# A change to a kernel

A Trainium2 kernel in Tile for eight cores. Each change is traced through the code before it is run; then its result is given, and at the end why.

## The inputs

From the reference program:

~~~python
kernel_name = 'mk_flamingo_gated_d1_seqx_r2_437b8b'
~~~

The reference program's inputs, by name, type and shape, before any split over the cores:

~~~text
x: bfloat16 [8, 1024, 512]
ctx_768: bfloat16 [8, 1024, 384]
g_xattn: bfloat16 [1]
g_ffn: bfloat16 [1]
L0_xattn_Wq: bfloat16 [512, 512]
L0_xattn_Wk: bfloat16 [384, 512]
L0_xattn_Wv: bfloat16 [384, 512]
L0_xattn_Wo: bfloat16 [512, 512]
L0_xattn_bo: bfloat16 [512]
L0_ffn_Wq: bfloat16 [512, 512]
L0_ffn_bq: bfloat16 [512]
L0_ffn_Wk: bfloat16 [512, 512]
L0_ffn_bk: bfloat16 [512]
L0_ffn_Wv: bfloat16 [512, 512]
L0_ffn_bv: bfloat16 [512]
L0_ffn_Wp: bfloat16 [512, 512]
L0_ffn_bp: bfloat16 [512]
L0_ffn_Wr: bfloat16 [15, 512]
L0_ffn_br: bfloat16 [15]
L0_ffn_Ws: bfloat16 [2, 512]
L0_ffn_bs: bfloat16 [2]
L0_ffn_temperature: bfloat16 [16, 1, 1]
L0_ffn_query_embedding: bfloat16 [16, 1, 32]
~~~

## The kernel

This version passes the check below. Parts that the changes do not touch are left out, as marked.

~~~python
from concourse import bass, mybir
from concourse.masks import make_identity
BF = mybir.dt.bfloat16
F32 = mybir.dt.float32
I32 = mybir.dt.int32
AF = mybir.ActivationFunctionType
ALU = mybir.AluOpType
AX = mybir.AxisListType
GROUPS = [list(range(8))]
LN_EPS = 1e-5
F_SHIFT = -28.0
R_LO = 1e-30
# ... lines 13 to 16 left out
def exact_path(tc, ins, out):
    nc = tc.nc
    V, S, T, G, SP = nc.vector, nc.scalar, nc.tensor, nc.gpsimd, nc.sync
    gd = nc.dram_tensor("gath_exact", [8, 128, 4096], BF)
    def bcast(ap, p=128):
        return ap.unsqueeze(0).to_broadcast([p] + list(ap.shape))
    with tc.sbuf_pool(name="ec", bufs=1) as ec, tc.sbuf_pool(name="ew", bufs=2) as ew, \
            tc.psum_pool(name="es", bufs=2) as es, tc.psum_pool(name="et", bufs=1) as et, \
            tc.psum_pool(name="em", bufs=2) as em:
        def load(nm, shape, src, tag=None):
# ... lines 27 to 33 left out
        x_sb = load("e_x", [128, 8, 512], ins["x"][0].rearrange("(t p) d -> p t d", p=128))
        c_sb = load("e_c", [128, 8, 384], ins["ctx_768"][0].rearrange("(t p) d -> p t d", p=128))
        ident = ec.tile([128, 128], BF, name="e_id")
        make_identity(nc, ident[:])
        nhalf = ec.tile([128, 16], F32, name="e_nh")
        V.memset(nhalf[:], -0.5)
        g2 = ec.tile([128, 2], BF, name="e_g2")
        SP.dma_start(out=g2[:, 0:1], in_=bcast(ins["g_xattn"][:]))
        SP.dma_start(out=g2[:, 1:2], in_=bcast(ins["g_ffn"][:]))
# ... lines 43 to 54 left out
        def tpose(dst, srcs, p=128):
# ... lines 56 to 62 left out
        def norm_T(dst, src):
            for t in range(8):
                st = ew.tile([128, 6], F32, name="e_st")
                mv = ew.tile([128, 2], F32, name="e_mv")
                V.bn_stats(st[:], src[:, t, :])
                V.bn_aggr(mv[:], st[:])
                rs = ew.tile([128, 1], F32, name="e_rs")
                G.tensor_scalar(rs[:], mv[:, 1:2], 1.0, LN_EPS, op0=ALU.mult, op1=ALU.add)
                G.tensor_tensor(rs[:], rs[:], nhalf[:, 0:1], op=ALU.pow)
                xn = ew.tile([128, 512], BF, name="e_xn")
# ... lines 73 to 88 left out
        def attend(dst, qT, kT, v, nh, hd, scale):
            for t in range(8):
                for h in range(nh):
                    r0, ct = (h * hd) % 128, (h * hd) // 128
# ... lines 93 to 108 left out
                    V.tensor_scalar(dst[:, t, h * hd:(h + 1) * hd], o[:, 0:hd], sm[:], None, op0=ALU.mult)
        cT = ec.tile([128, 3, 1024], BF, name="e_cT")
        xT = ec.tile([128, 4, 1024], BF, name="e_xT")
        qT = ec.tile([128, 4, 1024], BF, name="e_qT")
        kT = ec.tile([128, 4, 1024], BF, name="e_kT")
        v = ec.tile([128, 8, 512], BF, name="e_v")
        o = ec.tile([128, 8, 512], BF, name="e_o")
        x2 = ec.tile([128, 8, 512], F32, name="e_x2")
        rows_T(cT, c_sb, 3)
        norm_T(xT, x_sb)
        cols(qT, load_w("L0_xattn_Wq", 4), 4, xT)
        cols(kT, load_w("L0_xattn_Wk", 3), 3, cT)
        rows(cT, load_w("L0_xattn_Wv", 3), 3, lambda t, p: V.tensor_copy(v[:, t, :], p[:]))
        attend(o, qT, kT, v, 8, 64, 64 ** -0.5)
        rows_T(xT, o, 4)
        bo = load_b("L0_xattn_bo", ins["L0_xattn_bo"][:], 512)
        def add_x(t, p):
            V.tensor_tensor(x2[:, t, :], p[:], bo[:], op=ALU.add)
            V.scalar_tensor_tensor(x2[:, t, :], x2[:, t, :], tg[:, 0:1], x_sb[:, t, :], op0=ALU.mult, op1=ALU.add)
        rows(xT, load_w("L0_xattn_Wo", 4), 4, add_x)
        norm_T(xT, x2)
        def load_wT(nm):
            w = load_w(nm, 4)
            wT = ec.tile([128, 4, 512], BF, name="e_wT", tag="wT")
            for it in range(4):
                tpose(wT[:, it, :].rearrange("p (a o) -> p a o", a=4), [w[:, a, it * 128:(it + 1) * 128] for a in range(4)])
            return wT
        bias = {n: load_b(f"L0_ffn_{n}", ins[f"L0_ffn_{n}"][:], 512) for n in ("bq", "bk", "bv", "bp")}
        qe = load_b("L0_ffn_query_embedding", ins["L0_ffn_query_embedding"][:, 0, :].flatten(), 512)
        def heads(ap):
            return ap.rearrange("p (h d) -> p h d", d=32)
        def q_row(t, p):
            q = ew.tile([128, 512], F32, name="e_q")
            V.tensor_tensor(q[:], p[:], bias["bq"][:], op=ALU.add)
            sq = ew.tile([128, 512], F32, name="e_sq")
            V.tensor_tensor(sq[:], q[:], q[:], op=ALU.mult)
            n = ew.tile([128, 16], F32, name="e_n")
            V.tensor_reduce(n[:], heads(sq[:]), axis=AX.X, op=ALU.add)
            G.tensor_tensor(n[:], n[:], nhalf[:], op=ALU.pow)
            V.tensor_tensor(heads(q[:]), heads(q[:]), n[:].unsqueeze(2).to_broadcast([128, 16, 32]), op=ALU.mult)
            V.tensor_tensor(o[:, t, :], q[:], qe[:], op=ALU.add)
        rows(xT, load_wT("L0_ffn_Wq"), 4, q_row)
        rows_T(qT, o, 4)
        def k_row(t, p):
            q = ew.tile([128, 512], F32, name="e_q")
            V.tensor_tensor(q[:], p[:], bias["bk"][:], op=ALU.add)
            V.tensor_tensor(heads(o[:, t, :]), heads(q[:]), sp[:].unsqueeze(2).to_broadcast([128, 16, 32]), op=ALU.mult)
        rows(xT, load_wT("L0_ffn_Wk"), 4, k_row)
        rows_T(kT, o, 4)
        rows(xT, load_wT("L0_ffn_Wv"), 4, lambda t, p: V.tensor_tensor(v[:, t, :], p[:], bias["bv"][:], op=ALU.add))
        attend(o, qT, kT, v, 16, 32, 1.0)
        rows_T(xT, o, 4)
        wrs = ec.tile([17, 512], BF, name="e_wrs")
        SP.dma_start(out=wrs[0:15, :], in_=ins["L0_ffn_Wr"][:, :])
        SP.dma_start(out=wrs[15:17, :], in_=ins["L0_ffn_Ws"][:, :])
        brs = ec.tile([128, 17], BF, name="e_brs")
        SP.dma_start(out=brs[:, 0:15], in_=bcast(ins["L0_ffn_br"][:]))
        SP.dma_start(out=brs[:, 15:17], in_=bcast(ins["L0_ffn_bs"][:]))
# ... lines 167 to 169 left out
        def gate(t, p):
# ... lines 171 to 177 left out
            V.tensor_scalar(e[:, 0:15], l[:, 0:15], m8[:, 0:1], None, op0=ALU.subtract)
            V.tensor_scalar(e[:, 15:18], m8[:, 0:3], m8[:, 0:1], None, op0=ALU.subtract)
            V.tensor_scalar(e[:, 18:20], l[:, 15:17], m2[:], None, op0=ALU.subtract)
            S.activation(e[:], e[:], AF.Exp)
# ... lines 182 to 185 left out
            V.reciprocal(sm[:, 0:2], sm[:, 0:2])
# ... lines 187 to 194 left out
        for t in range(8):
            p = em.tile([128, 512], F32, name="e_pj")
            for i in range(4):
                T.matmul(p[:, 0:17], xT[:, i, t * 128:(t + 1) * 128], wrsT[:, i, :], start=i == 0, stop=i == 3)
            gate(t, p)
        def fin(t, p):
            q = ew.tile([128, 512], F32, name="e_q")
            V.scalar_tensor_tensor(q[:], p[:], g[:, t:t + 1], bias["bp"][:], op0=ALU.mult, op1=ALU.add)
            V.scalar_tensor_tensor(o[:, t, :], q[:], tg[:, 1:2], x2[:, t, :], op0=ALU.mult, op1=ALU.add)
        rows(xT, load_wT("L0_ffn_Wp"), 4, fin)
        with tc.collective(replica_groups=GROUPS, shared_outs=[gd[:, :, :]], sems=1) as cc:
            (recv,) = cc.sems
            inc = cc.remote_dma_broadcast_einops(gd[:, :, :], o[:].rearrange("p t c -> p (t c)"),
                                                 remote_sem=recv, repeat="R p f -> S R p f")
            cc.wait_inc(recv, inc, acquire=[gd[:, :, :]])
        for r in range(8):
            SP.dma_start(out=out[r, :, :].rearrange("(t p) d -> p t d", p=128),
                         in_=gd[r, :, :].rearrange("p (t d) -> p t d", d=512))
# ... lines 213 to 229 stand in the diff
    c_d = ins["ctx_768"][0]
    from contextlib import ExitStack
    with ExitStack() as es:
        cst = es.enter_context(tc.sbuf_pool(name="cst", bufs=1))
# ... lines 234 to 241 stand in the diff
            turn[kind] += 1
# ... lines 243 to 259 stand in the diff
        wT = [cst.tile([128, 4, 512], BF, name=f"wT{i}") for i in range(4)]
        wrsT = cst.tile([128, 4, 17], BF, name="wrsT")
        wrs = cst.tile([17, 512], BF, name="wrs")
        ident = cst.tile([128, 128], BF, name="ident")
        ones = cst.tile([128, 128], BF, name="ones")
        bo_b = cst.tile([128, 512], BF, name="bo_b")
        bq_b = cst.tile([128, 512], BF, name="bq_b")
        bv_b = cst.tile([128, 512], BF, name="bv_b")
        bp_b = cst.tile([128, 512], BF, name="bp_b")
        qe_b = cst.tile([128, 512], BF, name="qe_b")
# ... lines 270 to 278 stand in the diff
        tg = cst.tile([128, 2], F32, name="tg")
        nhalf = cst.tile([128, 4], F32, name="nhalf")
        rr = cst.tile([128, 192], F32, name="rr")
        rx = rr[:, 0:64].rearrange("p (c a q h) -> p c a q h", c=4, a=4, q=2)
        rf = rr[:, 64:192].rearrange("p (c a q h) -> p c a q h", c=4, a=4, q=2)
        def bcast(ap, p=128):
# ... lines 285 to 322 stand in the diff
        G.memset(vx[:, :, :, 64:65], 1.0)
        G.memset(vf[:, :, :, 32:33], 1.0)
        def transpose4(dst, srcs, eng=None):
            n = len(srcs)
            p = bank("mm", [128, 4, 128], BF)
            for i, s in enumerate(srcs):
                T.transpose(p[:, i, :], s, ident[:])
            if eng is S:
                S.copy(dst, p[:, 0:n, :])
# ... lines 332 to 376 stand in the diff
        def wrs_transpose():
            p = bank("mm", [128, 4, 18], BF)
            for i in range(4):
                T.transpose(p[:, i, 0:17], wrs[:, i * 128:(i + 1) * 128], ident[0:17, 0:17])
            V.tensor_copy(wrsT[:], p[:, :, 0:17])
# ... lines 382 to 387 stand in the diff
                for j in range(2):
                    kt = 2 * kp + k
                    T.matmul(s[:, j, k, :], kT[64 * j:64 * j + 64, pr, kt * 128:(kt + 1) * 128],
                             qT[64 * j:64 * j + 64, pr, c * 256:(c + 1) * 256],
                             start=True, stop=True, skip_group_check=True)
            p = pp.tile([128, 2, 2, 256], BF, name="p")
            S.activation(p[:], s[:], AF.Exp, scale=64 ** -0.5)
            P[("x", c, pr, kp)] = p
# ... lines 396 to 402 stand in the diff
            for k in range(2):
                for j in range(2):
                    for q in range(2):
                        T.matmul(a[:, q, j, :], p[:, j, k, q * 128:(q + 1) * 128], vx[:, 2 * kp + k, 2 * pr + j, 0:65],
                                 start=kp == 0 and k == 0 and j == 0 and q == 0, stop=kp == 3 and k == 1,
                                 skip_group_check=True)
            if kp == 3:
                r = rx[:, c, pr]
# ... lines 411 to 436 stand in the diff
                    for q in range(2):
                        T.matmul(a[:, q, 2 * u + j, :], p[:, j, k, q * 128:(q + 1) * 128],
                                 vf[:, 2 * kp + k, 4 * Q + 2 * u + j, 0:33],
# ... lines 440 to 459 stand in the diff
            transpose4(oT[t][:], [o[:, t % 2, i * 128:(i + 1) * 128] for i in range(4)])
        def xp2(t):
            p = bank("mm", [128, 512], F32)
            o = oT.pop(t)
# ... lines 464 to 475 stand in the diff
                ct = 2 * cp + j
                for i in range(4):
                    T.matmul(p[:, j, :], wT[0][:, i, ct * 128:(ct + 1) * 128], late["ynT"][:, i, c * 256:(c + 1) * 256],
                             start=i == 0, stop=i == 3, skip_group_check=True)
            for j in range(2):
                ct = 2 * cp + j
                V.tensor_scalar(fkT[:, ct, c * 256:(c + 1) * 256], p[:, j, :], bk_f[:, ct:ct + 1], spk[:, ct:ct + 1],
                                op0=ALU.add, op1=ALU.mult)
        def f_v(t):
            p = bank("mm", [128, 512], F32)
            for i in range(4):
                T.matmul(p[:], late["ynT"][:, i, t * 128:(t + 1) * 128], wT[1][:, i, :], start=i == 0, stop=i == 3)
            V.tensor_tensor(vf[:, t, :, 0:32], p[:].rearrange("p (h d) -> p h d", d=32),
                            bv_b[:].rearrange("p (h d) -> p h d", d=32), op=ALU.add)
        qrow = {}
        def f_q1(t):
            c, i = t // 2, t % 2
            if i == 0:
                qrow[c] = [wk.tile([128, 2, 512], F32, name="qr"), wk.tile([128, 32], F32, name="qs")]
            qr, qs = qrow[c]
            p = bank("mm", [128, 512], F32)
# ... lines 497 to 504 stand in the diff
            y = wk.tile([128, 32], F32, name="qy")
            u = wk.tile([128, 32], F32, name="qu")
            h = wk.tile([128, 32], F32, name="qh")
            V.tensor_scalar(u[:].bitcast(I32), a[:].bitcast(I32), 1, None, op0=ALU.logical_shift_right)
            V.tensor_scalar(y[:].bitcast(I32), u[:].bitcast(I32), -1.0, float(0x5F3759DF), op0=ALU.mult, op1=ALU.add)
            V.tensor_scalar(h[:], a[:], -0.5, None, op0=ALU.mult)
            for _ in range(3):
                V.tensor_tensor(u[:], y[:], y[:], op=ALU.mult)
# ... lines 513 to 519 stand in the diff
                G.tensor_tensor(qb[:], m[:], qe_b[:], op=ALU.add)
                qrow[(c, i)] = qb
        def f_q3(t):
            qb = qrow.pop((t // 2, t % 2))
            if t == 0:
                late["fqT"] = cst.tile([128, 4, 1024], BF, name="fqT", tag="A")
            transpose4(late["fqT"][:, :, t * 128:(t + 1) * 128], [qb[:, k * 128:(k + 1) * 128] for k in range(4)])
        hT = {}
        def fp0(c, Q):
            if Q == 0:
                hT[c] = wk.tile([128, 2, 4, 128], BF, name="hT")
            p = bank("mm", [128, 4, 128], BF)
            for i in range(2):
                T.transpose(p[:, i, :], osb[("f", c)][:, i, Q * 128:(Q + 1) * 128], ident[:])
            V.tensor_copy(hT[c][:, :, Q, :], p[:, 0:2, :])
        gt = {}
        def fp1(c):
            lg = bank("mm", [128, 2, 17], F32)
            for i in range(2):
                for k in range(4):
                    T.matmul(lg[:, i, :], hT[c][:, i, k, :], wrsT[:, k, :], start=i == 0 and k == 0, stop=k == 3,
                             skip_group_check=True)
            n = 2
            ls = wk.tile([128, n, 17], F32, name="ls")
            V.tensor_tensor(ls[:], lg[:], brs_b[:].unsqueeze(1).to_broadcast([128, n, 17]), op=ALU.add)
            e = wk.tile([128, n, 20], F32, name="e")
            m8 = wk.tile([128, n, 8], F32, name="m8")
            m2 = wk.tile([128, n], F32, name="m2")
            for i in range(n):
                V.max(m8[:, i, :], ls[:, i, 0:15])
            V.tensor_tensor(m2[:], ls[:, :, 15], ls[:, :, 16], op=ALU.max)
            V.tensor_tensor(e[:, :, 0:15], ls[:, :, 0:15], m8[:, :, 0:1].to_broadcast([128, n, 15]), op=ALU.subtract)
# ... lines 552 to 561 stand in the diff
            V.tensor_reduce(sm[:, :, 2], e[:, :, 15:18], axis=AX.X, op=ALU.add)
            rc = wk.tile([128, n, 2], F32, name="rc")
            V.reciprocal(rc[:], sm[:, :, 0:2])
            sw = wk.tile([128, n, 2], F32, name="sw")
            V.tensor_tensor(sw[:], e[:, :, 18:20], rc[:, :, 1:2].to_broadcast([128, n, 2]), op=ALU.mult)
            g = wk.tile([128, n], F32, name="g")
            gs = wk.tile([128, n], F32, name="gs")
# ... lines 569 to 572 left out
            V.tensor_tensor(g[:], g[:], gs[:], op=ALU.add)
            V.tensor_scalar(g[:], g[:], 2.0, tg[:, 1:2], op0=ALU.mult, op1=ALU.mult)
            gt[c] = g
            gt[("res", c)] = wk.tile([128, 2, 512], BF, name="res")
        def fp3(c, i):
            p = bank("mm", [128, 512], F32)
            for k in range(4):
# ... lines 580 to 600 stand in the diff
        flag = fl.tile([128, 1], I32, name="flag")
        flags = fl.tile([128, 8, 1], I32, name="flags")
        fsum = fl.tile([128, 1], I32, name="fsum")
        def in_range(lo, hi, k):
            V.tensor_scalar(okm[:, lo:hi], rr[:, lo:hi], R_LO, None, op0=ALU.is_ge)
            V.scalar_tensor_tensor(okm[:, lo:hi], rr[:, lo:hi], R_HI, okm[:, lo:hi], op0=ALU.is_le, op1=ALU.mult)
            V.tensor_reduce(cnt[:, k:k + 1], okm[:, lo:hi], axis=AX.X, op=ALU.add)
        def share_flag():
            V.tensor_tensor(cntb[:], cnt[:, 0:1], cnt[:, 1:2], op=ALU.add)
            p = bank("mm", [128, 1], F32)
            T.matmul(p[:], ones[:], cntb[:], start=True, stop=True)
            V.tensor_scalar(flag[:], p[:], float(128 * 192) - 0.5, None, op0=ALU.is_lt)
            with tc.collective(replica_groups=GROUPS, shared_outs=[flags[:]], sems=1) as cc:
                (recv,) = cc.sems
                inc = cc.remote_dma_broadcast_einops(flags[:], flag[:], remote_sem=recv, repeat="R p f -> S p R f")
# ... lines 616 to 627 stand in the diff
            V.tensor_scalar(tg[:], tg[:], -2.0, 1.0, op0=ALU.mult, op1=ALU.add)
# ... lines 629 to 753 stand in the diff
~~~

## The check

Each version is built for the chip and then run in the instruction-level simulator with its race detector on. The run must end, and the outputs must be finite and agree with the reference within bounds. A version can fail by a data race, a semaphore race, a deadlock, NaN or inf, wrong values, a read of memory that it has not written, or a refusal by the build. The simulator fills memory that was never written with NaN and refuses most reads of bytes that still belong to an earlier tile. Tile gives a tile its slot at its first write; tiles of one tag take their slots in the order in which the code first writes them, while other ready work may be reordered; a deadlock over slots is found when the kernel is built.

## Change 1, to the kernel above

~~~diff
--- before.py
+++ after.py
@@ -213,17 +213,11 @@
 def kernel(tc, ins, outs):
     nc = tc.nc
     out = outs[0]
-    V, S, T, G, SP = nc.vector, nc.scalar, nc.tensor, nc.gpsimd, nc.sync
-    x_d = ins["x"][0]
-    c_d = ins["ctx_768"][0]
-    sizes = [2, 2, 2, 1, 1]
-    gath = [nc.dram_tensor(f"gath{i}", [8, 128, 512 * n], BF) for i, n in enumerate(sizes)]
-    from contextlib import ExitStack
     with tc.sbuf_pool(name="fl", bufs=1) as fl:
-        bad = main_path(tc, ins, out, gath, fl)
+        bad = main_path(tc, ins, out, fl)
     with tc.If(bad != 0):
         exact_path(tc, ins, out)
-def main_path(tc, ins, out, gath, fl):
+def main_path(tc, ins, out, fl):
     nc = tc.nc
     V, S, T, G, SP = nc.vector, nc.scalar, nc.tensor, nc.gpsimd, nc.sync
     x_d = ins["x"][0]
@@ -234,8 +228,8 @@
         wk = es.enter_context(tc.sbuf_pool(name="wk", bufs=2))
         pp = es.enter_context(tc.sbuf_pool(name="pp", bufs=10))
         ps = es.enter_context(tc.psum_pool(name="ps", bufs=1))
-        ring = {"s": [0, 2], "av": [6, 4], "mm": [7, 5]}
-        turn = {"s": 0, "av": 0, "mm": 0}
+        ring = {"s": [0, 2], "ax": [6, 4], "af": [4], "mm": [7, 5]}
+        turn = {"s": 0, "ax": 0, "af": 0, "mm": 0}
         def bank(kind, shape, dt):
             r = ring[kind]
             b = r[turn[kind] % len(r)]
@@ -243,17 +237,17 @@
             n = "x".join(str(v) for v in shape[1:]) + ("b" if dt == BF else "")
             nm = f"{kind}{b}_{n}"
             return ps.tile(shape, dt, name=nm, tag=nm, offset=b * 2048)
-        x_sb = cst.tile([128, 8, 512], BF, name="x_sb")
+        x_sb = cst.tile([128, 8, 512], BF, name="x_sb", tag="G0")
         x2 = cst.tile([128, 8, 512], F32, name="x2")
         c_sb = cst.tile([128, 8, 384], BF, name="c_sb", tag="A")
         cT = cst.tile([128, 3, 1024], BF, name="cT", tag="Y")
-        xnT = cst.tile([128, 4, 1024], BF, name="xnT")
+        xnT = cst.tile([128, 4, 1024], BF, name="xnT", tag="G1")
         wq = cst.tile([128, 4, 512], BF, name="wq", tag="B")
         wkk = cst.tile([128, 3, 512], BF, name="wkk")
         wv = cst.tile([128, 3, 512], BF, name="wv")
         wo = cst.tile([128, 4, 512], BF, name="wo")
-        qT = cst.tile([128, 4, 1024], BF, name="qT")
-        kT = cst.tile([128, 4, 1024], BF, name="kT")
+        qT = cst.tile([128, 4, 1024], BF, name="qT", tag="G2")
+        kT = cst.tile([128, 4, 1024], BF, name="kT", tag="G3")
         vx = cst.tile([128, 8, 8, 66], BF, name="vx")
         fkT = cst.tile([128, 4, 1024], BF, name="fkT")
         vf = cst.tile([128, 8, 16, 34], BF, name="vf")
@@ -270,9 +264,9 @@
         brs_b = cst.tile([128, 17], BF, name="brs_b")
         bk_c = cst.tile([128, 4], BF, name="bk_c")
         bk_f = cst.tile([128, 4], F32, name="bk_f")
-        tm_c = cst.tile([128, 4], BF, name="tm_c")
+        tm_r = cst.tile([128, 16], BF, name="tm_r")
         spk = cst.tile([128, 4], F32, name="spk")
-        sp1 = cst.tile([128, 4], F32, name="sp1")
+        sp1 = cst.tile([128, 16], F32, name="sp1")
         bps = cst.tile([128, 512], F32, name="bps")
         bos = cst.tile([128, 512], F32, name="bos")
         g2 = cst.tile([128, 2], BF, name="g2")
@@ -285,38 +279,38 @@
             return ap.unsqueeze(0).to_broadcast([p] + list(ap.shape))
         SP.dma_start(out=x_sb[:, 0, :], in_=x_d[0:128, :])
         S.dma_start(out=x_sb[:, 1, :], in_=x_d[128:256, :])
-        with nc.allow_non_contiguous_dma(reason="tiny per-partition parameters"):
-            tv = ins["L0_ffn_temperature"][:, 0, 0].rearrange("(t g) -> g t", g=4)
-            for g in range(4):
-                G.dma_start(out=tm_c[g * 32:(g + 1) * 32, :], in_=tv[g:g + 1, :].to_broadcast([32, 4]))
-            G.dma_start(out=g2[:, 0:1], in_=bcast(ins["g_xattn"][:]))
-            G.dma_start(out=g2[:, 1:2], in_=bcast(ins["g_ffn"][:]))
-            G.dma_start(out=bk_c[:], in_=ins["L0_ffn_bk"][:].rearrange("(t p) -> p t", p=128))
-        SP.dma_start(out=c_sb[:, 0:4, :], in_=c_d[0:512, :].rearrange("(t p) c -> p t c", p=128))
+        SP.dma_start(out=tm_r[:], in_=bcast(ins["L0_ffn_temperature"][:, 0, 0]))
+        S.dma_start(out=c_sb[:, 0:2, :], in_=c_d[0:256, :].rearrange("(t p) c -> p t c", p=128))
+        SP.dma_start(out=g2[:, 0:1], in_=bcast(ins["g_xattn"][:]))
+        SP.dma_start(out=g2[:, 1:2], in_=bcast(ins["g_ffn"][:]))
+        SP.dma_start(out=c_sb[:, 2:4, :], in_=c_d[256:512, :].rearrange("(t p) c -> p t c", p=128))
         S.dma_start(out=wkk[:], in_=ins["L0_xattn_Wk"][:, :].rearrange("(a p) o -> p a o", p=128))
         SP.dma_start(out=wq[:], in_=ins["L0_xattn_Wq"][:, :].rearrange("(a p) o -> p a o", p=128))
-        S.dma_start(out=c_sb[:, 4:8, :], in_=c_d[512:1024, :].rearrange("(t p) c -> p t c", p=128))
+        SP.dma_start(out=c_sb[:, 4:8, :], in_=c_d[512:1024, :].rearrange("(t p) c -> p t c", p=128))
         SP.dma_start(out=wv[:], in_=ins["L0_xattn_Wv"][:, :].rearrange("(a p) o -> p a o", p=128))
         SP.dma_start(out=x_sb[:, 2:4, :], in_=x_d[256:512, :].rearrange("(t p) c -> p t c", p=128))
-        SP.dma_start(out=x_sb[:, 4:8, :], in_=x_d[512:1024, :].rearrange("(t p) c -> p t c", p=128))
         wraw = []
         def load_raw(nm):
             w = wk.tile([128, 4, 512], BF, name="wraw", bufs=3)
             SP.dma_start(out=w[:], in_=ins[nm][:, :].rearrange("(a p) i -> p a i", p=128))
             wraw.append(w)
         load_raw("L0_ffn_Wk")
+        load_raw("L0_ffn_Wq")
         SP.dma_start(out=wo[:], in_=ins["L0_xattn_Wo"][:, :].rearrange("(a p) o -> p a o", p=128))
         SP.dma_start(out=bo_b[:], in_=bcast(ins["L0_xattn_bo"][:]))
+        with nc.allow_non_contiguous_dma(reason="tiny per-partition parameters"):
+            SP.dma_start(out=bk_c[:], in_=ins["L0_ffn_bk"][:].rearrange("(t p) -> p t", p=128))
         SP.dma_start(out=bp_b[:], in_=bcast(ins["L0_ffn_bp"][:]))
-        for nm in ("L0_ffn_Wq", "L0_ffn_Wv", "L0_ffn_Wp"):
-            load_raw(nm)
+        SP.dma_start(out=x_sb[:, 4:8, :], in_=x_d[512:1024, :].rearrange("(t p) c -> p t c", p=128))
         SP.dma_start(out=bq_b[:], in_=bcast(ins["L0_ffn_bq"][:]))
         SP.dma_start(out=qe_b[:], in_=bcast(ins["L0_ffn_query_embedding"][:, 0, :].flatten()))
+        load_raw("L0_ffn_Wv")
         SP.dma_start(out=bv_b[:], in_=bcast(ins["L0_ffn_bv"][:]))
         SP.dma_start(out=wrs[0:15, :], in_=ins["L0_ffn_Wr"][:, :])
         SP.dma_start(out=wrs[15:17, :], in_=ins["L0_ffn_Ws"][:, :])
         SP.dma_start(out=brs_b[:, 0:15], in_=bcast(ins["L0_ffn_br"][:]))
         SP.dma_start(out=brs_b[:, 15:17], in_=bcast(ins["L0_ffn_bs"][:]))
+        load_raw("L0_ffn_Wp")
         make_identity(nc, ident[:])
         V.memset(nhalf[:], -0.5)
         V.memset(ones[:], 1.0)
@@ -332,45 +326,56 @@
             else:
                 V.tensor_copy(dst, p[:, 0:n, :])
         xn = {}
-        def ln_rows(src, key):
-            st = wk.tile([128, 6], F32, name="st", bufs=4)
-            mv = wk.tile([128, 2], F32, name="mv", bufs=4)
-            rs = wk.tile([128, 1], F32, name="rs", bufs=4)
-            V.bn_stats(st[:], src)
-            V.bn_aggr(mv[:], st[:])
-            G.tensor_scalar(rs[:], mv[:, 1:2], 1.0, LN_EPS, op0=ALU.mult, op1=ALU.add)
-            G.tensor_tensor(rs[:], rs[:], nhalf[:, 0:1], op=ALU.pow)
-            xn[key] = wk.tile([128, 512], BF, name="xn", bufs=4)
-            V.tensor_scalar(xn[key][:], src, mv[:, 0:1], rs[:], op0=ALU.subtract, op1=ALU.mult)
-        def ln_T(dst, t, key, eng=None):
-            v = xn.pop(key)
-            transpose4(dst[:, :, t * 128:(t + 1) * 128], [v[:, i * 128:(i + 1) * 128] for i in range(4)], eng)
-        def x_ln(t):
-            ln_rows(x_sb[:, t, :], ("x", t))
+        def ln_a(src, c, key):
+            mv = wk.tile([128, 2, 2], F32, name="mv", bufs=3)
+            rs = wk.tile([128, 2], F32, name="rs", bufs=3)
+            for i in range(2):
+                st = wk.tile([128, 6], F32, name="st", bufs=4)
+                V.bn_stats(st[:], src[:, 2 * c + i, :])
+                V.bn_aggr(mv[:, i, :], st[:])
+            G.tensor_scalar(rs[:], mv[:, :, 1], 1.0, LN_EPS, op0=ALU.mult, op1=ALU.add)
+            G.tensor_tensor(rs[:], rs[:], nhalf[:, 0:2], op=ALU.pow)
+            xn[(key, c)] = (mv, rs)
+        def ln_b(src, c, key):
+            mv, rs = xn.pop((key, c))
+            for i in range(2):
+                v = wk.tile([128, 512], BF, name="xn", bufs=4)
+                V.tensor_scalar(v[:], src[:, 2 * c + i, :], mv[:, i, 0:1], rs[:, i:i + 1], op0=ALU.subtract, op1=ALU.mult)
+                xn[(key, c, i)] = v
+        def ln_c(dst, c, i, key):
+            v = xn.pop((key, c, i))
+            t = 2 * c + i
+            transpose4(dst[:, :, t * 128:(t + 1) * 128], [v[:, k * 128:(k + 1) * 128] for k in range(4)])
+        def x_lna(c):
+            ln_a(x_sb, c, "x")
+        def x_lnb(c):
+            ln_b(x_sb, c, "x")
+        def x_lnc(c):
+            for i in range(2):
+                ln_c(xnT, c, i, "x")
+        def x_res(t):
             G.tensor_tensor(x2[:, t, :], x_sb[:, t, :], bos[:], op=ALU.add)
-        def x_lnT(t):
-            ln_T(xnT, t, ("x", t))
         def ctx_tile(t, eng=None):
             transpose4(cT[:, :, t * 128:(t + 1) * 128], [c_sb[:, t, i * 128:(i + 1) * 128] for i in range(3)], eng)
-        def x_q(cp, c, eng=None):
+        def x_q(ct0, n, c, eng=None):
             p = bank("mm", [128, 2, 256], F32)
-            for j in range(2):
-                ct = 2 * cp + j
+            for j in range(n):
+                ct = ct0 + j
                 for i in range(4):
                     T.matmul(p[:, j, :], wq[:, i, ct * 128:(ct + 1) * 128], xnT[:, i, c * 256:(c + 1) * 256],
                              start=i == 0, stop=i == 3, skip_group_check=True)
-            (S.copy if eng is S else V.tensor_copy)(qT[:, 2 * cp:2 * cp + 2, c * 256:(c + 1) * 256], p[:])
+            (S.copy if eng is S else V.tensor_copy)(qT[:, ct0:ct0 + n, c * 256:(c + 1) * 256], p[:, 0:n, :])
         def x_k(ct, c, eng=None):
             p = bank("mm", [128, 512], F32)
             for i in range(3):
                 T.matmul(p[:], wkk[:, i, ct * 128:(ct + 1) * 128], cT[:, i, c * 512:(c + 1) * 512],
                          start=i == 0, stop=i == 2)
             (S.copy if eng is S else V.tensor_copy)(kT[:, ct, c * 512:(c + 1) * 512], p[:])
-        def x_v(t):
+        def x_v(t, eng=None):
             p = bank("mm", [128, 512], F32)
             for i in range(3):
                 T.matmul(p[:], cT[:, i, t * 128:(t + 1) * 128], wv[:, i, :], start=i == 0, stop=i == 2)
-            V.tensor_copy(vx[:, t, :, 0:64], p[:].rearrange("p (h d) -> p h d", d=64))
+            (S.copy if eng is S else V.tensor_copy)(vx[:, t, :, 0:64], p[:].rearrange("p (h d) -> p h d", d=64))
         def w_transpose(wi, it):
             transpose4(wT[wi][:, it, :].rearrange("p (a o) -> p a o", a=4),
                        [wraw[(0, 2, 1, 3)[wi]][:, ot, it * 128:(it + 1) * 128] for ot in range(4)])
@@ -382,6 +387,7 @@
         P = {}
         acc = {}
         osb = {}
+        late = {}
         def x_s(c, pr, kp):
             s = bank("s", [128, 2, 2, 256], F32)
             for k in range(2):
@@ -396,7 +402,7 @@
         def x_av(c, pr, kp):
             p = P.pop(("x", c, pr, kp))
             if kp == 0:
-                acc["x"] = bank("av", [128, 2, 2, 65], F32)
+                acc["x"] = bank("ax", [128, 2, 2, 65], F32)
                 if pr == 0:
                     osb[("x", c)] = wk.tile([128, 2, 512], BF, name="osx")
             a = acc["x"]
@@ -411,26 +417,29 @@
                 V.reciprocal(r, a[:, :, :, 64])
                 V.tensor_tensor(osb[("x", c)][:, :, pr * 128:(pr + 1) * 128].rearrange("p q (h d) -> p q h d", d=64),
                                 a[:, :, :, 0:64], r.unsqueeze(3).to_broadcast([128, 2, 2, 64]), op=ALU.mult)
-        def f_s(c, Q, kp):
-            ss = [bank("s", [128, 2, 2, 256], F32) for _ in range(2)]
+        def f_s(c, Q, kp, us):
+            ss = {u: bank("s", [128, 2, 2, 256], F32) for u in us}
             for k in range(2):
-                for j in range(4):
-                    kt = 2 * kp + k
-                    T.matmul(ss[j // 2][:, j % 2, k, :], fkT[32 * j:32 * j + 32, Q, kt * 128:(kt + 1) * 128],
-                             late["fqT"][32 * j:32 * j + 32, Q, c * 256:(c + 1) * 256],
-                             start=True, stop=True, skip_group_check=True, tile_position=(32 * j, 0))
-            for u in range(2):
+                for u in us:
+                    for h in range(2):
+                        j, kt = 2 * u + h, 2 * kp + k
+                        T.matmul(ss[u][:, h, k, :], fkT[32 * j:32 * j + 32, Q, kt * 128:(kt + 1) * 128],
+                                 late["fqT"][32 * j:32 * j + 32, Q, c * 256:(c + 1) * 256],
+                                 start=True, stop=True, skip_group_check=True, tile_position=(32 * j, 0))
+            for u in us:
                 p = pp.tile([128, 2, 2, 256], BF, name="p")
                 S.activation(p[:], ss[u][:], AF.Exp, bias=F_SHIFT)
                 P[("f", c, Q, kp, u)] = p
-        def f_av(c, Q, kp, u, first, last, mode):
+        def f_av(c, Q, kp, u):
+            split = c < 2
             p = P.pop(("f", c, Q, kp, u))
+            first, last = split or kp == 0, split or kp == 3
             if first and u == 0:
-                acc["f"] = bank("av", [128, 2, 4, 33], F32)
+                acc["f"] = bank("af", [128, 2, 4, 33], F32)
                 if Q == 0 and kp == 0:
+                    osb[("f", c)] = wk.tile([128, 2, 512], BF, name="osf")
                     if c == 0:
-                        late["part"] = cst.tile([128, 4, 264], F32, name="part", tag="B")
-                    osb[("f", c)] = wk.tile([128, 2, 512], BF, name="osf")
+                        late["part"] = cst.tile([128, 2, 4, 264], F32, name="part", tag="B")
             a = acc["f"]
             for k in range(2):
                 for j in range(2):
@@ -440,20 +449,20 @@
                                  start=first and u == 0 and k == 0 and j == 0 and q == 0,
                                  stop=last and k == 1, skip_group_check=True)
             if last and u == 1:
-                pv = late["part"][:, Q].rearrange("p (q h d) -> p q h d", q=2, h=4)
-                if mode == "save":
-                    V.tensor_copy(pv, a[:])
-                    return
                 src = a[:]
-                if mode == "add":
-                    V.tensor_tensor(pv, pv, a[:], op=ALU.add)
+                if split:
+                    pv = late["part"][:, c, Q].rearrange("p (q h d) -> p q h d", q=2, h=4)
+                    if kp == 0:
+                        V.tensor_copy(pv, a[:])
+                    else:
+                        V.tensor_tensor(pv, pv, a[:], op=ALU.add)
                     src = pv
-                r = rf[:, c, Q]
-                V.reciprocal(r, src[:, :, :, 32])
-                V.tensor_tensor(osb[("f", c)][:, :, Q * 128:(Q + 1) * 128].rearrange("p q (h d) -> p q h d", d=32),
-                                src[:, :, :, 0:32], r.unsqueeze(3).to_broadcast([128, 2, 4, 32]), op=ALU.mult)
+                if kp == 3:
+                    r = rf[:, c, Q]
+                    V.reciprocal(r, src[:, :, :, 32])
+                    V.tensor_tensor(osb[("f", c)][:, :, Q * 128:(Q + 1) * 128].rearrange("p q (h d) -> p q h d", d=32),
+                                    src[:, :, :, 0:32], r.unsqueeze(3).to_broadcast([128, 2, 4, 32]), op=ALU.mult)
         oT = {}
-        late = {}
         def xp1(t):
             o = osb[("x", t // 2)]
             oT[t] = wk.tile([128, 4, 128], BF, name="oT", bufs=3)
@@ -464,12 +473,16 @@
             for i in range(4):
                 T.matmul(p[:], o[:, i, :], wo[:, i, :], start=i == 0, stop=i == 3)
             V.scalar_tensor_tensor(x2[:, t, :], p[:], tg[:, 0:1], x2[:, t, :], op0=ALU.mult, op1=ALU.add)
-            ln_rows(x2[:, t, :], ("y", t))
-            G.tensor_tensor(x2[:, t, :], x2[:, t, :], bps[:], op=ALU.add)
+        def y_lna(c):
+            ln_a(x2, c, "y")
+        def y_lnb(c):
+            ln_b(x2, c, "y")
         def xp3(t):
             if t == 0:
                 late["ynT"] = cst.tile([128, 4, 1024], BF, name="ynT", tag="Y")
-            ln_T(late["ynT"], t, ("y", t))
+            ln_c(late["ynT"], t // 2, t % 2, "y")
+        def x_bp(t):
+            G.tensor_tensor(x2[:, t, :], x2[:, t, :], bps[:], op=ALU.add)
         def f_k(cp, c):
             p = bank("mm", [128, 2, 256], F32)
             for j in range(2):
@@ -497,8 +510,12 @@
             for k in range(4):
                 T.matmul(p[:], late["ynT"][:, k, t * 128:(t + 1) * 128], wT[2][:, k, :], start=k == 0, stop=k == 3)
             V.tensor_tensor(qr[:, i, :], p[:], bq_b[:], op=ALU.add)
-            sq = wk.tile([128, 512], F32, name="sq")
+            sq = wk.tile([128, 512], F32, name="sq", bufs=3)
             G.tensor_tensor(sq[:], qr[:, i, :], qr[:, i, :], op=ALU.mult)
+            qrow[(c, i, "sq")] = sq
+        def f_q1b(t):
+            c, i = t // 2, t % 2
+            qs, sq = qrow[c][1], qrow.pop((c, i, "sq"))
             V.tensor_reduce(qs[:, i * 16:(i + 1) * 16], sq[:].rearrange("p (h d) -> p h d", d=32), axis=AX.X, op=ALU.add)
         def f_q2(c):
             qr, a = qrow[c]
@@ -513,7 +530,7 @@
                 V.tensor_tensor(u[:], u[:], h[:], op=ALU.mult)
                 V.scalar_tensor_tensor(y[:], u[:], 1.5, y[:], op0=ALU.add, op1=ALU.mult)
             for i in range(2):
-                m = wk.tile([128, 512], F32, name="sq")
+                m = wk.tile([128, 512], F32, name="sq", bufs=3)
                 G.tensor_tensor(m[:].rearrange("p (h d) -> p h d", d=32), qr[:, i, :].rearrange("p (h d) -> p h d", d=32),
                                 y[:, i * 16:(i + 1) * 16].unsqueeze(2).to_broadcast([128, 16, 32]), op=ALU.mult)
                 qb = wk.tile([128, 512], BF, name="qb", bufs=4)
@@ -552,10 +569,11 @@
             V.tensor_tensor(e[:, :, 15:18], m8[:, :, 0:3], m8[:, :, 0:1].to_broadcast([128, n, 3]), op=ALU.subtract)
             V.tensor_tensor(e[:, :, 18:20], ls[:, :, 15:17], m2[:].unsqueeze(2).to_broadcast([128, n, 2]), op=ALU.subtract)
             gt[c] = e
+        def fp1e(c):
+            S.activation(gt[c][:], gt[c][:], AF.Exp)
         def fp2(c):
             n = 2
             e = gt[c]
-            S.activation(e[:], e[:], AF.Exp)
             sm = wk.tile([128, n, 3], F32, name="sm")
             V.tensor_reduce(sm[:, :, 0], e[:, :, 0:15], axis=AX.X, op=ALU.add)
             V.tensor_reduce(sm[:, :, 1], e[:, :, 18:20], axis=AX.X, op=ALU.add)
@@ -580,21 +598,15 @@
                 T.matmul(p[:], hT[c][:, i, k, :], wT[3][:, k, :], start=k == 0, stop=k == 3)
             V.scalar_tensor_tensor(gt[("res", c)][:, i, :], p[:], gt[c][:, i:i + 1], x2[:, 2 * c + i, :],
                                    op0=ALU.mult, op1=ALU.add)
-        def send(gi, c, lo, hi):
-            gd = gath[gi]
-            with tc.collective(replica_groups=GROUPS, shared_outs=[gd[:, :, :]], sems=1) as cc:
+        def send(c, i):
+            t = 2 * c + i
+            gd = cst.tile([128, 8, 512], BF, name=f"gd{t}", tag=f"G{t % 4}")
+            with tc.collective(replica_groups=GROUPS, shared_outs=[gd[:]], sems=1) as cc:
                 (recv,) = cc.sems
-                inc = cc.remote_dma_broadcast_einops(
-                    gd[:, :, :], gt[("res", c)][:, lo:hi, :].rearrange("p t c -> p (t c)"),
-                    remote_sem=recv, repeat="R p f -> S R p f")
-                cc.wait_inc(recv, inc, acquire=[gd[:, :, :]])
-            r0 = (2 * c + lo) * 128
-            for r in range(0, 8, 2):
-                for t in range(hi - lo):
-                    eng = SP if (r // 2) % 2 == 0 else G
-                    eng.dma_start(
-                        out=out[r:r + 2, r0 + t * 128:r0 + (t + 1) * 128, :].rearrange("r p d -> p r d"),
-                        in_=gd[r:r + 2, :, t * 512:(t + 1) * 512].rearrange("r p d -> p r d"))
+                inc = cc.remote_dma_broadcast_einops(gd[:], gt[("res", c)][:, i, :], remote_sem=recv,
+                                                     repeat="R p f -> S p R f")
+                cc.wait_inc(recv, inc, acquire=[gd[:]])
+            SP.dma_start(out=out[:, t * 128:(t + 1) * 128, :].rearrange("r p d -> p r d"), in_=gd[:])
         cnt = fl.tile([128, 3], F32, name="cnt")
         cntb = fl.tile([128, 1], BF, name="cntb")
         okm = fl.tile([128, 192], F32, name="okm")
@@ -616,12 +628,16 @@
                 cc.wait_inc(recv, inc, acquire=[flags[:]])
             V.tensor_reduce(fsum[:], flags[:, :, 0], axis=AX.X, op=ALU.max)
         def params():
-            V.scalar_tensor_tensor(sp1[:], tm_c[:], -1.0, tm_c[:], op0=ALU.mult, op1=ALU.min)
+            V.scalar_tensor_tensor(sp1[:], tm_r[:], -1.0, tm_r[:], op0=ALU.mult, op1=ALU.min)
             S.activation(sp1[:], sp1[:], AF.Exp)
             S.activation(sp1[:], sp1[:], AF.Ln, bias=1.0)
             S.activation(tg[:], g2[:], AF.Exp, scale=2.0)
-            V.scalar_tensor_tensor(spk[:], tm_c[:], 0.0, sp1[:], op0=ALU.max, op1=ALU.add)
-            V.tensor_scalar(spk[:], spk[:], 32.0 ** -0.5, None, op0=ALU.mult)
+        def params2():
+            V.scalar_tensor_tensor(sp1[:], tm_r[:], 0.0, sp1[:], op0=ALU.max, op1=ALU.add)
+            for g in range(4):
+                V.tensor_scalar(spk[32 * g:32 * g + 32, :],
+                                sp1[32 * g:32 * g + 32, :].rearrange("p (t g) -> p t g", g=4)[:, :, g],
+                                32.0 ** -0.5, None, op0=ALU.mult)
             V.tensor_copy(bk_f[:], bk_c[:])
             V.tensor_scalar(tg[:], tg[:], 1.0, None, op0=ALU.add)
             V.reciprocal(tg[:], tg[:])
@@ -629,125 +645,133 @@
         def scaled_biases():
             V.tensor_scalar(bos[:], bo_b[:], tg[:, 0:1], None, op0=ALU.mult)
             V.tensor_scalar(bps[:], bp_b[:], tg[:, 1:2], None, op0=ALU.mult)
+        xs = [(c, pr, kp) for c in range(4) for pr in range(4) for kp in range(4)]
+        fu = [(c, Q, kp, u) for c, kps in ((0, (0,)), (0, (1,)), (1, (0,)), (1, (1,)))
+              for kp in kps for Q in range(4) for u in range(2)]
+        units = [("x",) + v for v in xs[:32]]
+        for i in range(32):
+            units.append(("x",) + xs[32 + i])
+            units.append(("f",) + fu[i])
+        quads = [(c, Q, kp) for kp in (2, 3) for c in range(2) for Q in range(4)]
+        quads += [(c, Q, kp) for c in range(2, 4) for Q in range(4) for kp in range(4)]
+        bgx, bgf = {}, {}
+        def at(i, *tasks):
+            bgx.setdefault(i, []).extend(tasks)
+        def af(i, *tasks):
+            bgf.setdefault(i, []).extend(tasks)
+        at(0, (ctx_tile, 4, S), (ctx_tile, 5, S), (x_q, 1, 1, 0), (ctx_tile, 6, S), (ctx_tile, 7, S), (x_k, 0, 1, S))
+        at(1, (x_k, 1, 0, S), (x_v, 0))
+        at(2, (x_v, 1), (x_v, 2, S), (x_q, 2, 2, 0))
+        at(3, (x_k, 1, 1, S), (x_v, 3))
+        at(4, (x_v, 4), (x_k, 2, 0, S))
+        at(5, (x_v, 5, S), (x_v, 6), (params2,))
+        at(6, (x_k, 2, 1, S), (x_v, 7), (x_lna, 1))
+        at(7, (x_lnb, 1), (x_k, 3, 0, S), (scaled_biases,))
+        at(8, (x_lnc, 1), (x_res, 0), (x_res, 1))
+        at(9, (x_k, 3, 1, S))
+        at(10, (x_q, 0, 2, 1))
+        at(12, (x_q, 2, 2, 1))
+        for it in range(4):
+            at(11 + it, (w_transpose, 0, it))
+            at(14 + it, (w_transpose, 2, it))
+            at(26 + it, (w_transpose, 1, it))
+            af(9 + it, (w_transpose, 3, it))
+        af(13, (wrs_transpose,))
+        at(14, (x_res, 2)); at(16, (x_res, 3)); at(32, (x_res, 4)); at(34, (x_res, 5)); at(52, (x_res, 6)); at(54, (x_res, 7))
+        at(22, (x_lna, 2)); at(24, (x_lnb, 2)); at(25, (x_lnc, 2)); at(27, (x_q, 0, 2, 2)); at(29, (x_q, 2, 2, 2))
+        at(44, (x_lna, 3)); at(46, (x_lnb, 3)); at(48, (x_lnc, 3)); at(52, (x_q, 0, 2, 3)); at(54, (x_q, 2, 2, 3))
+        for c, b, add in ((0, 18, at), (1, 34, at), (2, 65, at), (3, 0, af)):
+            h = 1 if add is at else 0
+            add(b, (xp1, 2 * c), (xp1, 2 * c + 1))
+            add(b + 1, (xp2, 2 * c))
+            add(b + 1 + h, (xp2, 2 * c + 1), (y_lna, c))
+            add(b + 2 + 2 * h, (y_lnb, c))
+            add(b + 3 + 2 * h, (xp3, 2 * c), (xp3, 2 * c + 1))
+            add(b + 4 + 3 * h, (f_k, 0, c))
+            add(b + 4 + 4 * h, (f_k, 1, c))
+            add(b + 6 + 5 * h, (x_bp, 2 * c))
+            add(b + 7 + 5 * h, (x_bp, 2 * c + 1))
+        def q_tasks(add, b, c, g):
+            add(b, (f_q1, 2 * c))
+            add(b + g, (f_q1, 2 * c + 1))
+            add(b + 2 * g, (f_q1b, 2 * c))
+            add(b + 3 * g, (f_q1b, 2 * c + 1), (f_q2, c))
+            add(b + 6 * g, (f_q3, 2 * c), (f_q3, 2 * c + 1))
+        q_tasks(at, 24, 0, 1)
+        q_tasks(at, 54, 1, 1)
+        q_tasks(af, 5, 2, 1)
+        q_tasks(af, 18, 3, 1)
+        at(31, (f_v, 0)); at(32, (f_v, 1)); at(45, (f_v, 2)); at(47, (f_v, 3))
+        at(78, (f_v, 4)); at(80, (f_v, 5)); af(5, (f_v, 6)); af(6, (f_v, 7))
+        def post_tasks(b, c):
+            af(b, (fp1, c)); af(b + 1, (fp1e, c)); af(b + 2, (fp2, c))
+            af(b + 3, (fp3, c, 0)); af(b + 4, (fp3, c, 1), (send, c, 0)); af(b + 5, (send, c, 1))
+        post_tasks(15, 0)
+        post_tasks(22, 1)
+        post_tasks(35, 2)
+        af(40, (in_range, 0, 160, 0))
         EP = mybir.EngineType
-        with tc.manual_schedule(engines={EP.PE, EP.Activation}):
-            ln_rows(x_sb[:, 0, :], ("x", 0))
-            ln_rows(x_sb[:, 1, :], ("x", 1))
+        with tc.manual_schedule(engines={EP.PE, EP.Activation, EP.DVE, EP.Pool}):
+            x_lna(0)
             params()
-            for t in range(4):
-                ctx_tile(t, S)
-            x_lnT(0)
-            x_lnT(1)
+            ctx_tile(0, S)
+            ctx_tile(1, S)
+            x_lnb(0)
+            ctx_tile(2, S)
+            ctx_tile(3, S)
+            x_lnc(0)
             x_k(0, 0, S)
-            x_q(0, 0)
-            xs = [(c, pr, kp) for c in range(4) for pr in range(4) for kp in range(4)]
-            fs = [(0, Q, kp) for Q in range(4) for kp in range(2)]
-            fs += [(0, Q, kp) for Q in range(4) for kp in range(2, 4)]
-            fs += [(c, Q, kp) for c in range(1, 4) for Q in range(4) for kp in range(4)]
-            bgx, bgf = {}, {}
-            def at(i, fn, *a):
-                bgx.setdefault(i, []).append((fn, a))
-            def af(i, fn, *a):
-                bgf.setdefault(i, []).append((fn, a))
-            at(0, ctx_tile, 4); at(0, ctx_tile, 5); at(0, ctx_tile, 6); at(0, ctx_tile, 7); at(0, x_k, 0, 1)
-            at(1, x_k, 1, 0); at(2, x_v, 0); at(2, x_v, 1); at(3, x_k, 1, 1); at(3, x_q, 1, 0)
-            at(4, x_v, 2); at(4, x_v, 3); at(5, x_k, 2, 0); at(5, x_v, 4); at(6, x_v, 5); at(6, x_k, 2, 1)
-            at(7, x_v, 6); at(7, x_v, 7); at(8, x_k, 3, 0); at(9, x_k, 3, 1)
-            at(7, scaled_biases)
-            at(8, x_ln, 2); at(9, x_ln, 3); at(11, x_lnT, 2); at(11, x_lnT, 3)
-            at(12, x_q, 0, 1); at(14, x_q, 1, 1)
-            for t in range(2):
-                at(12 + t, lambda t=t: G.tensor_tensor(x2[:, t, :], x_sb[:, t, :], bos[:], op=ALU.add))
-            for j in range(4):
-                at(16 + 2 * j, x_ln, 4 + j); at(18 + 2 * j, x_lnT, 4 + j)
-            at(26, x_q, 0, 2); at(27, x_q, 1, 2)
-            at(28, x_q, 0, 3); at(29, x_q, 1, 3)
-            for it in range(4):
-                at(12 + it, w_transpose, 0, it)
-                at(22 + it, w_transpose, 2, it)
-                at(36 + it, w_transpose, 1, it)
-                at(44 + it, w_transpose, 3, it)
-            at(48, wrs_transpose)
-            for c in range(3):
-                b = 16 * c + 20
-                for i in range(2):
-                    t = 2 * c + i
-                    at(b + 2 * i, xp1, t); at(b + 1 + 2 * i, xp2, t); at(b + 4 + 2 * i, xp3, t)
-                at(b + 8, f_k, 0, c); at(b + 9, f_k, 1, c)
-            for i in range(2):
-                at(32 + i, f_q1, i)
-                at(44 + i, f_q3, i)
-            at(35, f_q2, 0)
-            for t in range(4):
-                at(50 + 2 * t, f_v, t)
-            for i in range(2):
-                t = 6 + i
-                af(i, xp1, t); af(i, xp2, t); af(2 + i, xp3, t)
-            af(4, f_k, 0, 3); af(5, f_k, 1, 3)
-            for t in range(4, 8):
-                af(t + 2, f_v, t)
-            for c in range(1, 4):
-                b = {1: 6, 2: 20, 3: 34}[c]
-                if c == 1:
-                    b = 10 - 4
-                for i in range(2):
-                    af(b + i, f_q1, 2 * c + i)
-                    af(b + 6 + i, f_q3, 2 * c + i)
-                af(b + 3, f_q2, c)
-            for c in range(3):
-                b = 16 * (c + 1) + 3
-                af(b, fp1, c); af(b + 2, fp2, c)
-                af(b + 3, fp3, c, 0); af(b + 4, fp3, c, 1)
-                af(b + 5, send, c, c, 0, 2)
-            af(60, in_range, 0, 64 + 96, 0)
+            x_q(0, 1, 0)
+            def score(n):
+                un = units[n]
+                if un[0] == "x":
+                    x_s(*un[1:])
+                else:
+                    f_s(un[1], un[2], un[3], (un[4],))
             pend = []
-            def do_av(st):
-                if st[0] == "x":
-                    x_av(*st[1:])
-                    return
-                c, Q, kp, u = st[1:]
-                if c == 0:
-                    f_av(c, Q, kp, u, kp % 2 == 0, kp % 2 == 1, "save" if kp < 2 else "add")
-                else:
-                    f_av(c, Q, kp, u, kp == 0, kp == 3, "plain")
-            x_s(*xs[0])
-            for i, st in enumerate(xs):
-                if i + 1 < len(xs):
-                    x_s(*xs[i + 1])
-                pend.append(("x",) + st)
-                if len(pend) > 1 and i >= 5:
-                    do_av(pend.pop(0))
-                if len(pend) > 1 and i >= 8:
-                    do_av(pend.pop(0))
-                for fn, a in bgx.get(i, []):
+            def do_av():
+                un = pend.pop(0)
+                (x_av if un[0] == "x" else f_av)(*un[1:])
+            score(0)
+            for i, un in enumerate(units):
+                if i == 32:
+                    ring["ax"] = [6]
+                if i + 1 < len(units):
+                    score(i + 1)
+                pend.append(un)
+                if len(pend) > 1 and i >= 6:
+                    do_av()
+                if len(pend) > 1 and i >= 9:
+                    do_av()
+                for fn, *a in bgx.get(i, []):
                     fn(*a)
             while pend:
-                do_av(pend.pop(0))
-            ring.update(s=[0, 2, 4], av=[6], mm=[7])
-            f_s(*fs[0])
-            for i, st in enumerate(fs):
-                if i + 1 < len(fs):
-                    f_s(*fs[i + 1])
-                for u in range(2):
-                    pend.append(("f",) + st + (u,))
+                do_av()
+            ring.update(s=[0, 2, 4], af=[6], mm=[7])
+            f_s(*quads[0], (0, 1))
+            for i, st in enumerate(quads):
+                if i + 1 < len(quads):
+                    f_s(*quads[i + 1], (0, 1))
+                pend += [("f",) + st + (u,) for u in range(2)]
                 if len(pend) > 2:
-                    for u in range(2):
-                        do_av(pend.pop(0))
-                    pc, pQ, pk = fs[i - 1]
+                    do_av()
+                    do_av()
+                    pc, pQ, pk = quads[i - 1]
                     if pk == 3:
-                        bgf.setdefault(i + 1, []).append((fp0, (pc, pQ)))
-                for fn, a in bgf.get(i, []):
+                        bgf.setdefault(i + 1, []).insert(0, (fp0, pc, pQ))
+                for fn, *a in bgf.get(i, []):
                     fn(*a)
             ring.update(mm=[7, 0, 1, 2, 3])
             while pend:
-                do_av(pend.pop(0))
+                do_av()
             fp0(3, 3)
             fp1(3)
             in_range(160, 192, 1)
             share_flag()
+            fp1e(3)
             fp2(3)
             for i in range(2):
                 fp3(3, i)
-                send(3 + i, 3, i, i + 1)
+                send(3, i)
         bad = nc.values_load(fsum[0:1, 0:1], min_val=0, max_val=1)
     return bad
~~~

### Trace

**Step 1. The diff in order.**
- `kernel`/`main_path`: the DRAM `gath` tensors go, along with the argument.
- PSUM rings: "av" becomes "ax": [6, 4] and "af": [4].
- Tags: `x_sb` G0, `xnT` G1, `qT` G2, `kT` G3, all in `cst` with bufs=1.
- `tm_c` [128,4] becomes `tm_r` [128,16]; `sp1` widens to 16.
- Loads are reordered, and the small ones move from G to SP.
- Layer norm is split into `ln_a`/`ln_b`/`ln_c`, working on pairs of rows.
- `x_q` takes `ct0, n`; `x_v` takes an engine.
- `f_s` takes `us`; `f_av` derives `split`; `late["part"]` grows to [128,2,4,264] F32, tag "B".
- `f_q1` is split, "sq" gets bufs=3; `fp1e` is separated from `fp2`.
- `send` gathers into SBUF tiles `gd{t}`, tag `G{t%4}`.
- `params2` is new.
- The schedule is rebuilt: f units are interleaved with x units, and DVE and Pool join the manual schedule.

**Step 2. First use of names in the prologue.**
`x_lna(0)` reads `x_sb` rows 0 and 1, both loaded, and `nhalf[:, 0:2]`, set by memset. `params()` reads `tm_r` and `g2`, loaded by SP. `params2` at unit 5 reads `sp1` after its Exp and Ln, and writes `spk` in four slices of 32 partitions, starts 0, 32, 64, 96, with input and output on the same partitions. Head 4t+g for partition group g matches `"p (t g) -> p t g"`. `scaled_biases` at 7 follows `params2` at 5, and `x_res(0)` at 8 follows it. Nothing unwritten here.

**Step 3. Do the x scores have their operands?**
Unit n is scored at i = n-1, before the tasks of that i. Unit 2 (kp=2) is scored at i=1 and needs `kT` ct 0 second half: `(x_k, 0, 1, S)` is at 0. Unit 4 (pr=1) is scored at i=3: `x_q 1,1,0` at 0 and `x_k 1,0` at 1. Unit 6 is scored at 5: `x_k 1,1` at 3. Unit 14 is scored at 13: `x_k 3,1` at 9. Unit 16 (c=1) is scored at 15: `x_q` at 10 and 12. Unit 32 (c=2) is scored at 31: `x_q` at 27 and 29. Every producer precedes its reader.

**Step 4. Do the f scores have theirs?**
`units[33]` is f (0,0,0,0), scored at i=32. `fqT` for c=0 comes from `q_tasks(at, 24, 0, 1)`, `f_q3` at 30. `f_k` for c=0 has b=18, h=1: 25 and 26. `f_v` 0 and 1 are at 31 and 32. For kp=1, `fu[8]` is unit 49: `f_k` c=1 is at 41 and 42, `f_v` 2 and 3 at 45 and 47. For c=1, `fu[16]` is unit 65, scored at 64: `f_q3` at 60. These are covered.

**Step 5. Bank 4, shared by "ax" and "af".**
x groups of four units take banks 6, 4, 6, 4 and so on; the eighth group, units 28 to 31, takes bank 4. At i=32 `ring["ax"] = [6]`. Its last `x_av` (unit 31) is issued at i=32, and the first `f_av` (unit 33) at i=34, since `pend` retains one entry. Program order alone does not end the DVE read of the old group, but the two tiles share an offset of one PSUM pool, and Tile generates the semaphores for it. No fault is shown.

**Step 6. Tags "A" and "Y".**
`fqT` replaces `c_sb`, whose last reader is `ctx_tile 7` at unit 0; its first write is at unit 30. `ynT` replaces `cT`, whose last readers are `x_v 7` at 6 and `x_k 3,1` at 9; `xp3(0)` is at 18+3+2 = 23. Both old tiles are finished in program order before the new one is written.

**Step 7. Tag "B": is `wq` finished when `part` is first written?**
`wq = cst.tile([128, 4, 512], BF, name="wq", tag="B")` and `late["part"] = cst.tile([128, 2, 4, 264], F32, name="part", tag="B")` share one slot, because `cst` has bufs=1.

`part` is first written by `V.tensor_copy(pv, a[:])`, for c=0, Q=0, kp=0, u=1. That is `fu[1]`, unit 32 + 2*1 + 1 = 35, and its `f_av` runs at i=36.

`wq` is read by `T.matmul(p[:, j, :], wq[:, i, ...` in `x_q`. The calls are in the prologue, at 0, 2, 10, 12, 27, 29, and for c=3 `at(52, (x_q, 0, 2, 3)); at(54, (x_q, 2, 2, 3))`. So eight reads at 52 and eight at 54 come after i=36.

The slot of `wq` is released only after all its accessors, so the copy at i=36 waits for the PE matmuls of i=54.

**Step 8. Can PE reach i=54 while that copy waits?**
PE is in the manual schedule, so its order is as written. At i=38 `f_av` for unit 37, (0,1,0,0), has `first` true and u=0, and takes `bank("af", ...)`. "af" is `[4]` with one tag and the pool has bufs=1, so its first matmul needs the accumulator of Q=0 released. The reader of that accumulator is the blocked `tensor_copy`.

PE therefore stops at i=38, before `x_q(0,2,3)` at 52. The cycle is: `part` copy, release of `wq`, PE matmuls at 52 and 54, PE matmul of Q=1 at 38, accumulator in bank 4, `part` copy. DVE, also in written order, stops at the same copy and closes a second cycle: its later copies, such as those for `x_lnc 3` at 48, feed `xnT` for `x_q` at 52.

Could another schedule avoid it? Moving the reads at 52 ahead of the copy would break the written PE order. The earlier kernel wrote `part` in the f loop, after all x units, hence after every `x_q`; interleaving the f units removed that order.

**Step 9. The G tags and the sends.**
The first `send` is at `bgf` 19, after every x unit. `x_sb` is last read by `x_res 7` at 54, `xnT` at 54, `qT` and `kT` by the last `x_s`, unit 94. All are finished in order. Each tile is 8192 bytes, as is `gd`. `gd4` waits for the output DMA of `gd0`, which depends on nothing later on this core. Peers' ready signals come from the collective; its internals are not printed. No earlier fault arises here.

**Step 10. Operands and small slots.**
"sq" has three slots: two squares live, then `m` tiles after `f_q1b` frees them. "xn" has four slots, and pairs are consumed before the next pairs. The `spk` write and the `mv[:, :, 1]` read by Pool are SBUF operands. Growth is 4224 bytes for `part` and 2048 for "sq", small, and the full total cannot be formed. No refusal shows.

**Step 11. Weighing.**
The tag "B" cycle holds on every order that the manual schedule allows, and it stands before any instruction is simulated, since slots are assigned during the build. Nothing else found is a fault. The forecast is a deadlock over slots found by the build, between `part` and `wq`.

Verdict before the run: it deadlocks (chance of passing: 4 in 100).

### Result

The version was refused by the build.

~~~text
ValueError: Not enough space for pool "pp" with 20 kb per partition, max_allocated=0 in MemoryType.SB. There was 16.75 kb per partition left
Pool allocated at kernel.py:268
~~~

## Trying a fix

The build offers "pp" 16.75 kb, but ten tiles `[128, 2, 2, 256]` BF of 2 kb need 20 kb, so 3.25 kb is missing. The longer `late["part"]` sets this off: tag "B" grows from 4224 to 8448 bytes; the third "sq" buffer adds 2048. The overflow hides the slot deadlock of steps 7 and 8, where `part` waits for `wq`. A repair must free space, and here it can give `part` a slot that is dead by unit 36. `wv` is last read at unit 6, `wkk` at unit 9. One half of `part`, 4224 bytes, goes over each: 12544 bytes instead of 14592, leaving 18.75 kb. Scores and products hold at most eight "p" tiles (at i=6), so nine buffers, 18 kb, suffice and "sq" keeps its three.

~~~diff
--- before.py
+++ after.py
@@ -227,5 +227,5 @@
         cst = es.enter_context(tc.sbuf_pool(name="cst", bufs=1))
         wk = es.enter_context(tc.sbuf_pool(name="wk", bufs=2))
-        pp = es.enter_context(tc.sbuf_pool(name="pp", bufs=10))
+        pp = es.enter_context(tc.sbuf_pool(name="pp", bufs=9))
         ps = es.enter_context(tc.psum_pool(name="ps", bufs=1))
         ring = {"s": [0, 2], "ax": [6, 4], "af": [4], "mm": [7, 5]}
@@ -244,6 +244,6 @@
         xnT = cst.tile([128, 4, 1024], BF, name="xnT", tag="G1")
         wq = cst.tile([128, 4, 512], BF, name="wq", tag="B")
-        wkk = cst.tile([128, 3, 512], BF, name="wkk")
-        wv = cst.tile([128, 3, 512], BF, name="wv")
+        wkk = cst.tile([128, 3, 512], BF, name="wkk", tag="W0")
+        wv = cst.tile([128, 3, 512], BF, name="wv", tag="W1")
         wo = cst.tile([128, 4, 512], BF, name="wo")
         qT = cst.tile([128, 4, 1024], BF, name="qT", tag="G2")
@@ -439,6 +439,6 @@
                 if Q == 0 and kp == 0:
                     osb[("f", c)] = wk.tile([128, 2, 512], BF, name="osf")
-                    if c == 0:
-                        late["part"] = cst.tile([128, 2, 4, 264], F32, name="part", tag="B")
+                    if split:
+                        late[("part", c)] = cst.tile([128, 4, 264], F32, name=f"part{c}", tag=f"W{c}")
             a = acc["f"]
             for k in range(2):
@@ -452,5 +452,5 @@
                 src = a[:]
                 if split:
-                    pv = late["part"][:, c, Q].rearrange("p (q h d) -> p q h d", q=2, h=4)
+                    pv = late[("part", c)][:, Q].rearrange("p (q h d) -> p q h d", q=2, h=4)
                     if kp == 0:
                         V.tensor_copy(pv, a[:])
~~~

"pp" now asks for 18 kb of 18.75 kb. `part0` waits only for the reads of `wkk` up to unit 9 and `part1` for those of `wv` up to unit 6, so `wq` leaves the cycle. Nine "p" buffers cover the peak of eight, and the quad loop holds six. The risk is a fault that the refusal hid, most likely in the gathers into the shared G slots or in the new schedule; the printed order shows none. Chance of passing: 82 in 100.

The patched version passed the check.

The run confirms that the pools now fit and that no slot deadlock remains; the patched version was not run on a chip. The patch cures the fault for the check: the tiles really take less room. It gives up one of ten "p" buffers and keeps everything else of the change. The space saved and the new slots for `part` were tested only together, so neither hunk is proven alone.

## Why change 1 failed

The message gives the rule: a pool needs its whole size, every buffer included, at allocation and must fit in what the pools before it leave. Before the change the shorter `part` and two "sq" slots left roughly 2.8 KiB beyond what the last SBUF pool needs. The `gd` tiles add nothing, since each is as large as the former holder of its G slot.

On a chip. The build refuses this version, so no program exists and nothing reaches a chip.

The trace in hindsight. Step 10 went wrong: "small, and the full total cannot be formed". Growth of 6272 bytes is not small when the free room is unknown, and nearly every tile shape is printed. With small tiles rounded up to 32 bytes, `cst` comes to 137984, `wk` to 56768 and `fl` to 928 bytes: 195680. Against the roughly 208 KiB (212992 bytes) that the Trainium skill's SBUF page gives as usable, 17312 remain, 160 more than the message states and far below the 20480 that "pp" asks for.

Step 11's "Nothing else found is a fault" falls with it. The tag "B" cycle of steps 7 and 8 was never reached, so no run shows it. By the printed order it looks real: `x_q` for c=3 at 52 and 54 against the `part` copy at 36. The patched version does not have it, because its two `part` tiles take the slots of `wkk` and `wv`.

To carry over. To carry over: when a change enlarges a tile or raises `bufs` in a kernel that already fills much of SBUF, add up every pool that is open at the same time from the printed shapes, the later ones among them with their full `bufs` included, before calling the growth small.
